# A change to a kernel

A Trainium2 kernel in raw Bass. Each change is traced through the code before it is run; then its result is given, and at the end why.

## The inputs

From the reference program:

~~~python
kernel_name = 'mk_adaln_ffn_d4_seqx_r8_ef7d70'
~~~

The reference program's inputs, by name, type and shape:

~~~text
x: float32 [4, 256, 256]
fside_BxSxS_0: float32 [4, 256, 256]
cond_512: float32 [4, 64]
L0_cond_w: float32 [256]
L0_cond_u: float32 [256]
L0_ffn_router_w: float32 [16, 256]
L0_ffn_w_gate: float32 [16, 256, 176]
L0_ffn_w_up: float32 [16, 256, 176]
L0_ffn_w_down: float32 [16, 176, 256]
L0_ffn_sh_gate: float32 [256, 704]
L0_ffn_sh_up: float32 [256, 704]
L0_ffn_sh_down: float32 [704, 256]
L0_ffn_sh_gate_w: float32 [256, 1]
L1_cond_w: float32 [256]
L1_cond_u: float32 [256]
L1_ffn_W_gate: float32 [16, 256]
L1_ffn_W_qkv: float32 [768, 256]
L2_cond_w: float32 [256]
L2_cond_u: float32 [256]
L2_ffn_weight: bfloat16 [256, 256]
L2_ffn_bias: bfloat16 [256]
L3_cond_w: float32 [256]
L3_cond_u: float32 [256]
L3_ffn_wg: float32 [256, 8]
L3_ffn_w1: float32 [8, 128, 256]
L3_ffn_w2: float32 [8, 256, 128]
~~~

## The kernel

This version passes the check below. Parts that the changes do not touch are left out, as marked.

~~~python
from contextlib import ExitStack
import numpy as np
import concourse.bass as bass
from concourse import mybir
from concourse.alu_op_type import AluOpType as ALU
F32 = mybir.dt.float32
F32R = mybir.dt.float32r
BF16 = mybir.dt.bfloat16
FP8 = mybir.dt.float8e4
ACT = mybir.ActivationFunctionType
AX = mybir.AxisListType
P = 128
LAYERS = 4
B, T, C, TE = 4, 256, 256, 64
N = B * T
CH = C // P
COLS = CH * N
HB = CH * B
PAIR = 2 * T
PAIRS = HB // 2
PAIR_ORDER = (0, 2, 1, 3)
Q4 = 512
TILES = N // P
E0, I_MOE, I_SH, K0 = 16, 176, 704, 4
GATES = E0 + 1
ROWS0 = E0 * I_MOE + I_SH
CHUNKS = -(-ROWS0 // (2 * P)) * 2
WCOLS = 2 * CH * P + C
RAWCOLS = WCOLS + P
# ... lines 30 to 35 stand in the diff
VGAP = 3 * HD
VW = 3 * VGAP + 2 * HD
GROUPS = 6
PCOLS = GROUPS * Q4
BLOCKS = 2 * B
CAP = 30.0
LOW = -3.0e38
def at_least(eng, sem, value):
    if isinstance(value, int) and value <= 0:
        return
    eng.wait_ge(sem, value)
def build(nc, a, out):
    ctx = ExitStack()
    with ctx:
        def sb(name, shape, dt=F32):
            return ctx.enter_context(nc.sbuf_tensor(name, shape, dt))
        def sem(name):
            return ctx.enter_context(nc.semaphore(name))
        bank = [ctx.enter_context(nc.psum_tensor(f"bank{i}", [P, Q4], F32)) for i in range(8)]
        x = sb("x", [P, COLS])
        f = sb("f", [P, COLS])
        mix = sb("mix", [P, LAYERS * COLS])
        sig = sb("sig", [P, 2, Q4])
# ... lines 59 to 85 left out
        identb = sb("identb", [P, P], BF16)
# ... lines 87 to 129 left out
        qs = sb1("qs", [P, HEADS // 2, N], F32R)
        negmask = sb1("negmask", [P, P], BF16)
# ... lines 132 to 135 left out
        keys_t = sb1("keys_t", [P, N], F32R)
        nmax = sb1("nmax", [P, 2, 2, HEADS // 2])
        nmx = sb1("nmx", [P, 2, 2, 2, HEADS // 2], F32R)
        nmx_t = sb1("nmx_t", [2 * HEADS, 2, P])
        pexp = [sb1(f"pexp{i}", [P, PCOLS]) for i in range(2)]
        rden = sb1("rden", [P // 2, Q4])
        yt = sb1("yt", [P, 2, T])
        own1.close()
        own2 = ExitStack()
        def sb2(name, shape, dt=F32):
            return own2.enter_context(nc.sbuf_tensor(name, shape, dt))
        xq = sb2("xq", [P, COLS], FP8)
        y2a = sb2("y2a", [P, 2, Q4], BF16)
        y2b = sb2("y2b", [P, 2, Q4], BF16)
        w3a_hi = sb2("w3a_hi", [P, CH, E3 * H3], F32R)
        w3a_lo = sb2("w3a_lo", [P, CH, E3 * H3], F32R)
        w3b_hi = sb2("w3b_hi", [P, E3, C], F32R)
# ... lines 153 to 161 stand in the diff
        w3b_raw = mix[:, 0:COLS].rearrange("p (e n) -> p e n", e=E3)
        ctx.enter_context(nc.allow_low_precision(reason="exact splits into float32r parts"))
        d_f = [sem("d_f0"), sem("d_f1")]
# ... lines 165 to 182 left out
        v_dscan = sem("v_dscan")
        v_nscan = sem("v_nscan")
        v_guard = sem("v_guard")
# ... lines 186 to 192 stand in the diff
        t_rout = sem("t_rout")
        v_r = sem("v_r")
        c_r = sem("c_r")
# ... lines 196 to 208 left out
        v_x = sem("v_x")
# ... lines 210 to 214 left out
        p_const = sem("p_const")
        d_spread = sem("d_spread")
        d_sel3 = sem("d_sel3")
        t_qc = sem("t_qc")
        c_qc = sem("c_qc")
# ... lines 220 to 226 stand in the diff
        v_red = sem("v_red")
        v_k1 = sem("v_k1")
        v_kst = sem("v_kst")
        v_val = sem("v_val")
        t_kt = sem("t_kt")
        c_kt = sem("c_kt")
        t_a = sem("t_a")
        v_nmax = sem("v_nmax")
        v_nmx = sem("v_nmx")
        t_nmx = sem("t_nmx")
# ... lines 237 to 241 left out
        t_pv = sem("t_pv")
        v_rden = sem("v_rden")
        v_y = sem("v_y")
# ... lines 245 to 256 left out
        v_h3 = sem("v_h3")
        c_h3 = sem("c_h3")
        v_h3lo = sem("v_h3lo")
        t_d3 = sem("t_d3")
# ... lines 261 to 282 left out
        def guard_den(v, st, part):
            cut = slice(part * T, (part + 1) * T)
            v.tensor_scalar(out=df[:, st, cut], in0=df[:, st, cut], scalar1=1e-8, scalar2=None,
                            op0=ALU.max).then_inc(v_guard, 1)
        def invert_den(v, st, part, quarter, k):
            cut = slice(part * T + quarter * P, part * T + (quarter + 1) * P)
            v.wait_ge(v_guard, 2 * k + part + 1)
            v.reciprocal(df[:, st, cut], df[:, st, cut]).then_inc(v_den, 1)
        def finish_mix(v, l, p, st, num):
            for j in range(2):
                cut = slice(j * T, (j + 1) * T)
# ... lines 294 to 296 left out
        def pool_dkv(g, l, p, st):
            g.tensor_tensor(out=dkv[:, st, :], in0=mixed(l, p * PAIR, PAIR), in1=f[:, p * PAIR:(p + 1) * PAIR],
                            op=ALU.mult).then_inc(p_dkv, 1)
        def pool_sums(g, l, p, st, k):
            g.wait_ge(v_dscan, 4 * (k + 1))
            g.tensor_tensor(out=df[:, st, :], in0=df[:, st, :], in1=db[:, st, :], op=ALU.add).then_inc(p_dsum, 1)
            g.wait_ge(c_ek, 2)
            g.wait_ge(p_dsum, k + 1)
            g.tensor_tensor(out=df[:, st, :], in0=df[:, st, :], in1=mixed(l, p * PAIR, PAIR), op=ALU.add).then_inc(p_den, 1)
            g.wait_ge(v_nscan, 4 * (k + 1))
            g.tensor_tensor(out=nf[:, st, :], in0=nf[:, st, :], in1=nb[:, st, :], op=ALU.add).then_inc(p_nsum, 1)
            g.wait_ge(p_nsum, k - PAIRS + 1)
            g.tensor_tensor(out=nf[:, st, :], in0=nf[:, st, :], in1=dkv[:, st, :], op=ALU.add).then_inc(p_num, 1)
        def chunk(i):
            return slice(PAIR_ORDER[i] * Q4, (PAIR_ORDER[i] + 1) * Q4)
        def of_batch(buf, b, layer=0):
            return buf[:, layer * COLS:(layer + 1) * COLS].rearrange("p (h n) -> p h n", h=CH)[:, :, b * T:(b + 1) * T]
        def halves(buf):
# ... lines 315 to 324 stand in the diff
        ALIST = [[(r, m, nm) for m in range(0, 8, nm) for r in range(2)] for nm in (4, 2)]
# ... lines 326 to 331 stand in the diff
            w = T if kc == 0 else P
            at = (0 if kc == 0 else 8 * T) + (r * 4 + m) * w
            return buf[k % 2][:, at:at + nm * w]
        def cond_dve(v, l, add):
            add(0)
            add(1)
            for i in range(5):
                if i < 4:
                    v.wait_ge(c_sig, 4 * l + i + 1)
                    v.wait_ge(v_mix, 8 * l + 8)
# ... lines 342 to 348 stand in the diff
                    v.wait_ge(c_shi, (4 if l == 1 else 8) + i)
                    v.tensor_tensor(out=s_lo[:, chunk(i - 1)], in0=s[:, chunk(i - 1)], in1=s_hi[:, chunk(i - 1)].bitcast(F32),
                                    op=ALU.subtract).then_inc(v_slo, 1)
        @block.sync
        def _(sp):
            sp.dma_start(temb[:, :, :], a["temb"].rearrange("(o b) t -> o b t", o=1).to_broadcast([P, B, TE])).then_inc(d_small, 16)
            sp.dma_start(wcol[:, :, :], a["w"]).then_inc(d_small, 16)
            sp.dma_start(ucol[:, :, :], a["u"]).then_inc(d_small, 16)
            for h in range(CH):
                sp.dma_start(f[:, h * N:(h + 1) * N], a["fT"][h * P:(h + 1) * P, :]).then_inc(d_f[h], 16)
# ... lines 359 to 387 left out
        def _(c):
# ... lines 389 to 393 left out
            for h in range(CH):
                cut = slice(h * N, (h + 1) * N)
                c.wait_ge(v_cap, 2 * h + 1)
                c.activation(ek[:, cut], ek[:, cut], ACT.Exp).then_inc(c_ek, 1)
                c.wait_ge(v_cap, 2 * h + 2)
                c.activation(mix[:, cut], mix[:, cut], ACT.Exp).then_inc(c_euk, 1)
            c.wait_ge(d_in, 32)
            for p in PAIR_ORDER:
                cut = slice(p * PAIR, (p + 1) * PAIR)
# ... lines 403 to 419 stand in the diff
                    if last and n == 1:
                        c.wait_ge(d_w1, 32)
                        c.activation(wq_hi[:, :, :], w1raw[:, :, 0:C], ACT.Copy).then_inc(c_w1, 1)
                        c.activation(wkv_hi[:, :, :], w1raw[:, :, C:3 * C], ACT.Copy).then_inc(c_w1, 1)
                    c.wait_ge(t_g, 4 * i + n + 1)
                    at_least(c, v_up, 4 * i + n - 1)
                    c.activation(sil[:, hf, :], bank[4][:, :], ACT.Silu).then_inc(c_sil, 1)
                    if first and n == 0:
                        for j in range(2):
                            c.wait_ge(t_rtr, j + 1)
                            c.activation(gate_t[:, j * Q4:(j + 1) * Q4], bank[7 - j][0:2 * GATES, :], ACT.Copy).then_inc(c_gate, 1)
                    if hf == 0 and not (last and ch == 1):
                        at_least(c, t_down, 4 * i + 2 * ch)
                        c.wait_ge(d_raw[1 - ch], 16 * (i + 1 + ch))
                        c.activation(whi[1 - ch][:, :], raw[:, 1 - ch, :], ACT.Copy).then_inc(c_whi, 1)
# ... lines 435 to 446 left out
            for n in range(4):
# ... lines 448 to 451 left out
                c.activation(qc_hi[:, n % 2, (n // 2) * Q4:(n // 2 + 1) * Q4], bank[5 + n % 2][:, :], ACT.Copy).then_inc(c_qc, 1)
            def key_copy(t):
                c.wait_ge(t_kt, t + 1)
                c.activation(keys_t[:, t * P:(t + 1) * P], bank[6 + t % 2][:, 0:P], ACT.Copy).then_inc(c_kt, 1)
            for t in range(TILES + 3):
                if t < TILES:
                    c.wait_ge(t_kv, t + 1)
                    at_least(c, v_red, t - 1)
# ... lines 460 to 467 stand in the diff
                c.wait_ge(t_nmx, t + 1)
                at_least(c, d_nmx[t % 2], 32 * (t // 2))
                c.activation(nmx_t[:, t % 2, :], bank[6][0:2 * HEADS, 0:P], ACT.Copy).then_inc(c_nmx, 1)
            for t in range(AHEAD):
                maxima(t)
            for k in range(BLOCKS):
                for gi in range(GROUPS):
                    g = k * GROUPS + gi
                    c.wait_ge(t_b, g + 1)
                    kc, r, m, nm = BLIST[gi]
                    at_least(c, t_pv, k - 1)
                    c.activation(p_at(pexp, k, kc, r, m, nm), bank[2 + g % 2][:, :], ACT.Exp, scale=HD ** -0.5).then_inc(c_p, 1)
                    if gi == 1 and k >= 1 and k + AHEAD - 1 < TILES:
# ... lines 481 to 487 stand in the diff
            c.activation(w3b_hi[:, :, :], w3b_raw, ACT.Copy).then_inc(c_w3, 1)
            for i in range(6):
                if i < 4:
                    q = PAIR_ORDER[i]
                    c.wait_ge(t_l2, i + 1)
                    at_least(c, v_x, 4 + TILES + i - 1)
                    c.activation(y2a[:, i % 2, :], bank[q][:, :], ACT.Copy, scale=scale2[:, 0:1]).then_inc(c_y2, 1)
# ... lines 495 to 501 left out
            def hidden3(n):
                c.wait_ge(t_h3, n + 1)
# ... lines 504 to 510 stand in the diff
            for j in range(2):
                c.wait_ge(t_rtr, 2 + j + 1)
                c.activation(gate3_t[:, j * Q4:(j + 1) * Q4], bank[7 - j][0:2 * E3, :], ACT.Copy).then_inc(c_gate, 1)
            for n in range(2 * E3):
# ... lines 515 to 522 stand in the diff
            v.tensor_reduce(out=tsum[:, :], in_=temb[:, :, :], op=ALU.add, axis=AX.X).then_inc(v_tf, 1)
            v.memset(db[:, :, T - 1::T], 0.0).then_inc(v_zero, 1)
            v.memset(nb[:, :, T - 1::T], 0.0).then_inc(v_zero, 1)
            for h in range(CH):
                cut = slice(h * N, (h + 1) * N)
                v.wait_ge(d_f[h], 16)
                v.tensor_scalar(out=ek[:, cut], in0=f[:, cut], scalar1=CAP, scalar2=None, op0=ALU.min).then_inc(v_cap, 1)
                if h == 0:
                    v.wait_ge(d_small, 48)
                v.tensor_scalar(out=mix[:, cut], in0=f[:, cut], scalar1=ucol[:, 0, h:h + 1], scalar2=CAP,
                                op0=ALU.add, op1=ALU.min).then_inc(v_cap, 1)
            v.wait_ge(c_tf, 1)
            v.tensor_scalar(out=tdecay[:, :], in0=tf[:, :], scalar1=0.5, scalar2=0.5, op0=ALU.mult, op1=ALU.add).then_inc(v_tf, 1)
            for h in range(CH):
                v.tensor_scalar(out=tmul[:, h, :], in0=tf[:, :], scalar1=0.2, scalar2=0.8, op0=ALU.mult, op1=ALU.add).then_inc(v_tf, 1)
# ... lines 538 to 543 left out
            for k in range(PAIRS + 1):
# ... lines 545 to 552 left out
                if k >= 1:
# ... lines 554 to 560 left out
                    v.wait_ge(v_den, 4 * k)
                    v.wait_ge(t_num, k)
                    finish_mix(v, 0, p, (k - 1) % 2, bank[(k - 1) % 2])
# ... lines 564 to 570 stand in the diff
                    v.tensor_scalar(out=mix[:, l * COLS + h * N:l * COLS + (h + 1) * N], in0=f[:, cut],
                                    scalar1=ucol[:, l, h:h + 1], scalar2=CAP, op0=ALU.add, op1=ALU.min).then_inc(v_cap, 1)
            v.wait_ge(c_shi, PAIRS)
            v.tensor_tensor(out=s_lo[:, COLS - PAIR:COLS], in0=s[:, COLS - PAIR:COLS], in1=s_hi[:, COLS - PAIR:COLS].bitcast(F32),
                            op=ALU.subtract).then_inc(v_slo, 1)
            v.wait_ge(t_rout, 1)
            lg = bank[7][:, :].rearrange("p (t e) -> p t e", t=TILES)[:, :, 0:E0]
            v.tensor_reduce(out=rmax[:, :], in_=lg, op=ALU.max, axis=AX.X).then_inc(v_r, 1)
            v.wait_ge(v_r, 1)
            v.tensor_tensor(out=prob[:, :, 0:E0], in0=lg, in1=rmax[:, :].unsqueeze(2).to_broadcast([P, TILES, E0]),
                            op=ALU.subtract).then_inc(v_r, 1)
            v.memset(prob[:, :, E0:EP], -1.0).then_inc(v_r, 1)
            v.wait_ge(c_r, 1)
            v.tensor_reduce(out=rsum[:, :], in_=prob[:, :, 0:E0], op=ALU.add, axis=AX.X).then_inc(v_r, 1)
# ... lines 585 to 617 left out
            def body(i, wkv):
                l, p, k = wkv if wkv else (0, 0, 0)
                st = p % 2
                for n in range(4):
                    ch, hf = n // 2, n % 2
# ... lines 623 to 661 left out
            def queries_low(n):
                cut = slice((n // 2) * Q4, (n // 2 + 1) * Q4)
# ... lines 664 to 680 left out
            v.tensor_tensor(out=prob[:, :, 0:HEADS], in0=prob[:, :, 0:HEADS],
                            in1=rsum[:, :].unsqueeze(2).to_broadcast([P, TILES, HEADS]), op=ALU.mult).then_inc(v_r, 1)
            v.wait_ge(v_r, R0 + 6)
            v.tensor_reduce(out=rmax[:, :], in_=prob[:, :, 0:HEADS], op=ALU.max, axis=AX.X).then_inc(v_r, 1)
# ... lines 685 to 692 left out
            v.tensor_tensor(out=repl[:, :, 0:HEADS], in0=repl[:, :, 0:HEADS], in1=prob[:, :, 0:HEADS],
                            op=ALU.not_equal).then_inc(v_k1, 1)
            v.wait_ge(v_k1, TILES + 1)
# ... lines 696 to 703 stand in the diff
                v.wait_ge(v_red, t + 1)
                at_least(v, t_kt, t - 1)
                v.tensor_copy(kst[:, u, :, 0:REP:2, :],
                              kv1[:, u, 0, :].unsqueeze(1).unsqueeze(1).to_broadcast([P, 2, 2, HD])).then_inc(v_kst, 1)
                v.tensor_scalar(out=vals[:, t, VGAP:VGAP + HD], in0=kv1[:, u, 1, :], scalar1=rmax[:, t:t + 1], scalar2=None,
                                op0=ALU.mult).then_inc(v_val, 1)
# ... lines 710 to 745 stand in the diff
            for k in range(CH):
# ... lines 747 to 764 stand in the diff
            for b in range(1, B):
                peak_of(b)
            v.wait_ge(v_peak, 6)
            v.tensor_reduce(out=peak2[:, 0:1], in_=peak[:, 0:CH * B], op=ALU.max, axis=AX.X).then_inc(v_peak, 1)
            v.tensor_reduce(out=peak2[:, 1:2], in_=peak[:, CH * B:CH * B + CH], op=ALU.max, axis=AX.X).then_inc(v_peak, 1)
# ... lines 770 to 772 left out
            v.reciprocal(peakinv[:, :], peakall[:, :]).then_inc(v_peak, 1)
            v.tensor_tensor(out=scale2[:, :], in0=peakall[:, 0:1], in1=peakall[:, 1:2], op=ALU.mult).then_inc(v_peak, 1)
            v.wait_ge(v_peak, 11)
            v.tensor_scalar(out=w2q[:, :, :], in0=w2in[:, :, :], scalar1=peakinv[:, 1:2], scalar2=None,
                            op0=ALU.mult, saturate=False).then_inc(v_wq2, 1)
# ... lines 778 to 808 left out
            v.reciprocal(rsum[:, :], rsum[:, :]).then_inc(v_r, 1)
            v.wait_ge(v_r, R3 + 6)
            v.tensor_tensor(out=prob[:, :, 0:E3], in0=prob[:, :, 0:E3],
                            in1=rsum[:, :].unsqueeze(2).to_broadcast([P, TILES, E3]), op=ALU.mult).then_inc(v_r, 1)
            v.wait_ge(v_r, R3 + 7)
            v.tensor_scalar(out=gates[:, :, 0:E3], in0=prob[:, :, 0:E3], scalar1=1.0, scalar2=None, op0=ALU.add).then_inc(v_r, 1)
            v.wait_ge(v_r, R3 + 8)
            v.tensor_tensor(out=gates[:, :, 0:E3], in0=gates[:, :, 0:E3], in1=prob[:, :, 0:E3], op=ALU.subtract).then_inc(v_r, 1)
            v.wait_ge(v_r, R3 + 9)
            v.tensor_tensor(out=gates[:, :, 0:E3], in0=gates[:, :, 0:E3], in1=repl[:, :, 0:E3], op=ALU.mult).then_inc(v_r, 1)
            v.wait_ge(v_r, R3 + 10)
            v.tensor_copy(gsplit3[:, :, 0, :], gates[:, :, 0:E3]).then_inc(v_r, 1)
            v.wait_ge(v_r, R3 + 11)
            v.tensor_tensor(out=gsplit3[:, :, 1, :], in0=gates[:, :, 0:E3], in1=gsplit3[:, :, 0, :].bitcast(F32),
                            op=ALU.subtract).then_inc(v_r, 1)
# ... lines 824 to 833 stand in the diff
                v.tensor_tensor(out=x[:, chunk(i)], in0=bank[PAIR_ORDER[i]][:, :], in1=x[:, chunk(i)], op=ALU.add).then_inc(v_x, 1)
        @block.gpsimd
        def _(g):
# ... lines 837 to 840 left out
            for k, p in enumerate(PAIR_ORDER):
                cut = slice(p * PAIR, (p + 1) * PAIR)
                g.wait_ge(c_ek, p // 2 + 1)
                g.tensor_tensor(out=ekv[:, cut], in0=ek[:, cut], in1=f[:, cut], op=ALU.mult).then_inc(p_ekv, 1)
# ... lines 845 to 851 left out
            for k, p in enumerate(PAIR_ORDER[:-1]):
                cut = slice(p * PAIR, (p + 1) * PAIR)
# ... lines 854 to 895 left out
            g.memset(kst[:, :, :, REP - 1, 0:2].bitcast(F32), 1.0).then_inc(p_const, 1)
            g.memset(vals[:, :, :], 0.0).then_inc(p_id, 1)
            g.wait_ge(p_id, 5)
            g.memset(vals[:, :, 2 * VGAP + HD:2 * VGAP + 2 * HD], 1.0).then_inc(p_const, 1)
            for t in range(TILES):
# ... lines 901 to 904 left out
                g.tensor_tensor(out=kv4, in0=kv4,
                                in1=repl[:, t, 0:HEADS].unsqueeze(1).unsqueeze(3).to_broadcast([P, 2, HEADS, HD]),
                                op=ALU.mult).then_inc(p_kv, 1)
            for i in range(BLOCKS * GROUPS):
                kc, r, m, nm = BLIST[i % GROUPS]
                g.wait_ge(c_p, i + 1)
# ... lines 911 to 916 stand in the diff
            g.wait_ge(c_w3, 1)
            g.tensor_tensor(out=w3a_lo[:, :, :], in0=w3a_raw, in1=w3a_hi[:, :, :].bitcast(F32), op=ALU.subtract).then_inc(p_w3, 1)
            g.wait_ge(c_w3, 2)
            g.tensor_tensor(out=w3b_lo[:, :, :], in0=w3b_raw, in1=w3b_hi[:, :, :].bitcast(F32), op=ALU.subtract).then_inc(p_w3, 1)
        @block.tensor
        def _(t):
            mm = nc.tensor.matmul
            t.wait_ge(p_id, 2)
            rv = bank[7][:, :].rearrange("p (t e) -> p t e", t=TILES)
            for k in range(PAIRS + 1):
                if k < PAIRS:
                    t.wait_ge(p_dkv, k + 1)
                    t.wait_ge(v_nscan, 4 * (k + 1))
                    at_least(t, v_mix, 2 * (k - 1))
                    mm(bank[k % 2][:, :], ident[:, :], dkv[:, k % 2, :], start=True, stop=False)
# ... lines 932 to 938 stand in the diff
                            last = mm(rv[:, i, 0:GATES], s[:, h * N + i * P:h * N + (i + 1) * P], rw[:, h, :],
                                      start=(h == 0), stop=(h == CH - 1))
            last.then_inc(t_rout, 1)
            t.wait_ge(p_slo, 3)
            t.wait_ge(v_slo, 1)
            def down(slot, hf, n_done, first, last):
                t.wait_ge(c_hhi, n_done)
                t.wait_ge(v_hlo, n_done)
                for ch in range(CH):
                    cols = slice(2 * CH * P + ch * P, 2 * CH * P + (ch + 1) * P)
# ... lines 949 to 953 left out
            def body(i, first, final=False):
                for n in range(4):
                    ch, hf = n // 2, n % 2
# ... lines 957 to 968 left out
                    if first and n == 0:
                        t.wait_ge(v_r, R0)
                        for j in range(2):
                            for q in range(4):
                                last = nc.tensor.transpose(bank[7 - j][0:2 * GATES, q * P:(q + 1) * P],
                                                           gsplit[:, 4 * j + q, :, :].rearrange("p a e -> p (a e)").bitcast(F32),
                                                           ident[:, :])
                            last.then_inc(t_rtr, 1)
                        t.wait_ge(c_gate, 2)
                    at_least(t, v_hid, 4 * i + n)
                    mm(bank[6][:, :], whi[ch][0:2 * GATES, WCOLS:RAWCOLS], gate_t[:, hf * Q4:(hf + 1) * Q4],
                       start=True, stop=True).then_inc(t_cb, 1)
                    if not (first and n == 0):
                        down((ch - 1 + hf) % 2, 1 - hf, 4 * i + n, first and n in (1, 2), final and n == 3)
            body(0, True)
            with t.Fori(1, HALF_IT - 1) as i:
                body(i, False)
# ... lines 986 to 992 stand in the diff
                        m = mm(r[:, i, 0:width], s[:, k * N + i * P:k * N + (i + 1) * P], w[:, k, :],
                               start=(k == 0), stop=(k == CH - 1))
                if j == 1:
                    m.then_inc(t_rout, 1)
            def key_rows(i):
                t.wait_ge(v_kst, 2 * i + 2)
                at_least(t, c_kt, i - 1)
# ... lines 1000 to 1005 left out
            for n in range(4):
# ... lines 1007 to 1009 left out
                at_least(t, v_qc, n - 1)
                w = slice((n % 2) * P, (n % 2 + 1) * P)
                for k in range(CH):
                    r = slice(k * N + (n // 2) * Q4, k * N + (n // 2 + 1) * Q4)
                    mm(bank[5 + n % 2][:, :], wq_hi[:, k, w], s_hi[:, r], start=(k == 0), stop=False)
                    mm(bank[5 + n % 2][:, :], wq_hi[:, k, w], s_lo[:, r], start=False, stop=False)
# ... lines 1016 to 1021 stand in the diff
                    for k in range(CH):
                        r = slice(k * N + i * P, k * N + (i + 1) * P)
                        mm(bank[i % 2][:, :], s_hi[:, r], wkv_hi[:, k, :], start=(k == 0), stop=False)
                        mm(bank[i % 2][:, :], s_lo[:, r], wkv_hi[:, k, :], start=False, stop=False)
                        last = mm(bank[i % 2][:, :], s_hi[:, r], wkv_lo[:, k, :], start=False, stop=(k == CH - 1))
                    last.then_inc(t_kv, 1)
                if i == 1:
                    t.wait_ge(v_qc, 4)
                if 1 <= i <= TILES:
# ... lines 1031 to 1057 stand in the diff
                nc.tensor.transpose(bank[6][0:2 * HEADS, 0:P], nmx[:, i % 2, :, :, :].rearrange("p r a m -> p (r a m)").bitcast(F32),
                                    ident[:, :]).then_inc(t_nmx, 1)
            def scores(g):
                k = g // GROUPS
                kc, r, m, nm = BLIST[g % GROUPS]
                m0 = (k % 2) * 4 + m
                at = (k // 2) * T
                rows = slice(r * HROWS, (r + 1) * HROWS)
                at_least(t, c_p, g - 1)
                mm(bank[2 + g % 2][:, :].rearrange("p (m q) -> p m q", m=nm), keys_t[rows, at + kc * P:at + (kc + 1) * P],
                   qs[rows, m0:m0 + nm, at + kc * P:at + T], start=True, stop=True).then_inc(t_b, 1)
            def times_values(k, part):
                jobs = [(0, 0), (1, 0), (1, 1), (1, 2), (1, 3), (0, 1), (0, 2), (0, 3)]
                if part == 0:
                    t.wait_ge(p_sel, GROUPS * (k + 1))
                    t.wait_ge(v_val, 2 * (k // 2) + 2)
                    t.wait_ge(p_const, 4)
                    at_least(t, v_y, 2 * (k - 1))
                for n in range(part * len(jobs) // 5, (part + 1) * len(jobs) // 5):
                    kc, j = jobs[n]
                    w = T - kc * P
                    weights = p_at(pexp, k, kc, j % 2, 0, 4).rearrange("p (g m q) -> p g m q", g=2, m=2)[:, :, j // 2, :]
                    values = vals[:, 2 * (k // 2) + kc, VGAP - j * HD:VGAP - j * HD + P]
                    last = mm(bank[k % 2][:, :].rearrange("p (g q) -> p g q", g=2)[:, :, T - w:T], values, weights,
# ... lines 1082 to 1092 stand in the diff
                    t.wait_ge(d_nmx[0], 32 * (k // 2 + 1))
                    t.wait_ge(d_nmx[1], 32 * (k // 2 + 1))
                for gi in range(GROUPS):
                    if k < BLOCKS:
                        scores(k * GROUPS + gi)
                    if k + AHEAD < TILES:
                        for ai in ASTEPS[(k + AHEAD) % 2][gi]:
                            scores_for_maxima(k + AHEAD, ai)
                    if gi == 1 and k >= 1 and k + AHEAD - 1 < TILES:
                        maxima_rows(k + AHEAD - 1)
# ... lines 1103 to 1105 left out
            for i, q in enumerate(PAIR_ORDER):
                t.wait_ge(v_xq, 2 if i < 2 else 4)
                for k in range(CH):
                    last = mm(bank[q][:, :], w2q[:, k, (q // 2) * P:(q // 2 + 1) * P],
# ... lines 1110 to 1113 left out
            def hidden3(n):
                e, hf = n // 2, n % 2
# ... lines 1116 to 1130 left out
            for j in range(2):
                for i in range(4):
                    last = nc.tensor.transpose(bank[7 - j][0:2 * E3, i * P:(i + 1) * P],
                                               gsplit3[:, 4 * j + i, :, :].rearrange("p a e -> p (a e)").bitcast(F32), ident[:, :])
                last.then_inc(t_rtr, 1)
            t.wait_ge(c_gate, 4)
            def down3(n):
                t.wait_ge(c_h3, n + 1)
                t.wait_ge(v_h3lo, n + 1)
                e, hf = n // 2, n % 2
# ... lines 1141 to 1149 stand in the diff
                if n + LEAD3 < 2 * E3:
# ... lines 1151 to 1158 stand in the diff
    cm = lambda v: np_.ascontiguousarray(np_.asarray(v).reshape(N, C).T)
    g = {k: np_.asarray(v) for k, v in inputs.items()}
    a = {"xT": cm(g["x"]), "fT": cm(g["fside_BxSxS_0"]), "temb": g["cond_512"]}
    for n in ("w", "u"):
        a[n] = np_.ascontiguousarray(np_.stack([g[f"L{l}_cond_{n}"].reshape(CH, P) for l in range(LAYERS)]).transpose(2, 0, 1))
    a["router"] = np_.ascontiguousarray(np_.concatenate([g["L0_ffn_router_w"].T, g["L0_ffn_sh_gate_w"]], axis=1))
    def rows(e, sh):
# ... lines 1166 to 1210 left out
~~~

## The check

Each version is built for the chip and then run in the instruction-level simulator with its race detector on. The run must end, and the outputs must be finite and agree with the reference within bounds. A version can fail by a data race, a semaphore race, a deadlock, NaN or inf, wrong values, a read of memory that it has not written, or a refusal by the build. The simulator fills memory that was never written with NaN and refuses most reads of bytes that still belong to an earlier tile.

## Change 1, to the kernel above

~~~diff
--- before.py
+++ after.py
@@ -30,6 +30,7 @@
 HEADS, HD = 16, 16
 E3, H3, K3 = 8, 128, 4
 LEAD3 = 4
+HID3 = 3
 ACT3 = LEAD3 + 2
 REP = 4
 HROWS = REP * HD
@@ -153,9 +154,9 @@
         w3b_lo = sb2("w3b_lo", [P, E3, C], F32R)
         sel3 = sb2("sel3", [2 * E3, E3, P], F32R)
         act3 = sb2("act3", [P, ACT3, Q4])
-        hid3 = sb2("hid3", [P, 2, Q4])
-        hid3_hi = sb2("hid3_hi", [P, 2, Q4], F32R)
-        hid3_lo = sb2("hid3_lo", [P, 2, Q4], F32R)
+        hid3 = sb2("hid3", [P, HID3, Q4])
+        hid3_hi = sb2("hid3_hi", [P, HID3, Q4], F32R)
+        hid3_lo = sb2("hid3_lo", [P, HID3, Q4], F32R)
         gate3_t = sb2("gate3_t", [2 * E3, N], F32R)
         own2.close()
         w3a_raw = f[:, :].rearrange("p (k n) -> p k n", k=CH)
@@ -186,7 +187,7 @@
         v_den = sem("v_den")
         v_mix = sem("v_mix")
         c_sig = sem("c_sig")
-        v_s = sem("v_s")
+        s_ready = sem("s_ready")
         c_shi = sem("c_shi")
         v_slo = sem("v_slo")
         p_slo = sem("p_slo")
@@ -220,7 +221,6 @@
         v_qc = sem("v_qc")
         t_qs = sem("t_qs")
         c_qs = sem("c_qs")
-        v_qs = sem("v_qs")
         t_kv = sem("t_kv")
         c_kv = sem("c_kv")
         p_kv = sem("p_kv")
@@ -315,10 +315,10 @@
             return buf.rearrange("p (h n) -> p h n", h=CH)
         def sigmoid_of(c, l, i):
             c.wait_ge(v_x, (i + 1) if l == 1 else 4 + TILES + i + 1)
-            c.wait_ge(v_s, 4 * l + i - 1)
+            c.wait_ge(s_ready, 4 * l + i - 1)
             c.activation(sig[:, i % 2, :], x[:, chunk(i)], ACT.Sigmoid).then_inc(c_sig, 1)
         def high_of(c, l, i):
-            c.wait_ge(v_s, 4 * l + i + 1)
+            c.wait_ge(s_ready, 4 * l + i + 1)
             c.activation(s_hi[:, chunk(i)], s[:, chunk(i)], ACT.Copy).then_inc(c_shi, 1)
         R0 = 33
         R3 = R0 + 9
@@ -326,6 +326,7 @@
         BLIST = [(kc, r, m, nm) for kc, nm in ((0, 2), (1, 4)) for m in range(0, 4, nm) for r in range(2)]
         AHEAD = 3
         ASTEPS = [[[0], [1], [2], [3], [], []], [[0, 1], [2, 3], [4], [5], [6], [7]]]
+        EARLY = {5: [(0, gi) for gi in range(4)], 6: [(1, gi) for gi in range(4)], 7: [(1, gi) for gi in range(4, 8)]}
         def a_before(t):
             return sum(len(ALIST[i % 2]) for i in range(t))
         def p_at(buf, k, kc, r, m, nm):
@@ -342,7 +343,7 @@
                     if l == 3:
                         v.wait_ge(v_xq, 4)
                     v.tensor_tensor(out=s[:, chunk(i)], in0=sig[:, i % 2, :],
-                                    in1=mix[:, l * COLS + chunk(i).start:l * COLS + chunk(i).stop], op=ALU.mult).then_inc(v_s, 1)
+                                    in1=mix[:, l * COLS + chunk(i).start:l * COLS + chunk(i).stop], op=ALU.mult).then_inc(s_ready, 1)
                 if i < 2:
                     add(i + 2)
                 if i >= 1:
@@ -403,17 +404,20 @@
                 c.activation(s[:, cut], x[:, cut], ACT.Sigmoid).then_inc(c_sig, 1)
             for k, p in enumerate(PAIR_ORDER):
                 cut = slice(p * PAIR, (p + 1) * PAIR)
-                c.wait_ge(v_s, k + 1)
+                c.wait_ge(s_ready, k + 1)
                 c.activation(s_hi[:, cut], s[:, cut], ACT.Copy).then_inc(c_shi, 1)
             c.wait_ge(d_raw[0], 16)
             c.activation(whi[0][:, :], raw[:, 0, :], ACT.Copy).then_inc(c_whi, 1)
-            for l in range(1, LAYERS):
+            def exp_euk(l):
                 c.wait_ge(v_cap, 2 * CH + 2 * l)
                 c.activation(mixed(l, 0, COLS), mixed(l, 0, COLS), ACT.Exp).then_inc(c_euk, 1)
+            exp_euk(1)
             c.wait_ge(v_r, 2)
             c.activation(prob[:, :, 0:E0], prob[:, :, 0:E0], ACT.Exp).then_inc(c_r, 1)
             c.wait_ge(t_rout, 1)
             c.activation(rsg[:, :], bank[7][:, :].rearrange("p (t e) -> p t e", t=TILES)[:, :, E0], ACT.Exp, scale=-1.0).then_inc(c_r, 1)
+            exp_euk(2)
+            exp_euk(3)
             def body(i, first, last):
                 for n in range(4):
                     ch, hf = n // 2, n % 2
@@ -460,8 +464,9 @@
                     c.activation(kvs[:, t % 2, :], bank[t % 2][:, :], ACT.Copy).then_inc(c_kv, 1)
                 if 1 <= t <= TILES:
                     u = t - 1
-                    c.wait_ge(t_qs, 2 * u + 1)
-                    c.activation(qs[:, u % 4 * 2, (u // 4) * Q4:(u // 4 + 1) * Q4], bank[2][:, :], ACT.Copy).then_inc(c_qs, 1)
+                    for j in range(2):
+                        c.wait_ge(t_qs, 2 * u + j + 1)
+                        c.activation(qs[:, u % 4 * 2 + j, (u // 4) * Q4:(u // 4 + 1) * Q4], bank[2 + j][:, :], ACT.Copy).then_inc(c_qs, 1)
                 if t >= 3:
                     key_copy(t - 3)
             def maxima(t):
@@ -481,7 +486,7 @@
                         maxima(k + AHEAD - 1)
             for b in range(B):
                 c.wait_ge(v_x, 4 + 2 * b + 2)
-                c.wait_ge(v_s, 8 + b - 1)
+                c.wait_ge(s_ready, 8 + b - 1)
                 c.activation(halves(sig[:, b % 2, :]), of_batch(x, b), ACT.Sigmoid).then_inc(c_sig, 1)
             c.wait_ge(d_w3, 32)
             c.activation(w3a_hi[:, :, :], w3a_raw, ACT.Copy).then_inc(c_w3, 1)
@@ -504,7 +509,7 @@
                 at_least(c, v_h3, n - ACT3 + 1)
                 c.activation(act3[:, n % ACT3, :], bank[4 + n % 2][:, :], ACT.Relu).then_inc(c_act3, 1)
             for n in range(LEAD3):
-                if n == 2:
+                if n == 1:
                     c.wait_ge(v_r, R3 + 3)
                     c.activation(prob[:, :, 0:E3], prob[:, :, 0:E3], ACT.Exp).then_inc(c_r, 1)
                 hidden3(n)
@@ -515,8 +520,8 @@
                 if n + LEAD3 < 2 * E3:
                     hidden3(n + LEAD3)
                 c.wait_ge(v_h3, n + 1)
-                at_least(c, t_d3, n - 1)
-                c.activation(hid3_hi[:, n % 2, :], hid3[:, n % 2, :], ACT.Copy).then_inc(c_h3, 1)
+                at_least(c, t_d3, n - HID3 + 1)
+                c.activation(hid3_hi[:, n % HID3, :], hid3[:, n % HID3, :], ACT.Copy).then_inc(c_h3, 1)
         @block.vector
         def _(v):
             v.wait_ge(d_small, 48)
@@ -564,7 +569,7 @@
                     cut = slice(p * PAIR, (p + 1) * PAIR)
                     v.wait_ge(v_mix, 2 * k)
                     v.wait_ge(c_sig, k)
-                    v.tensor_tensor(out=s[:, cut], in0=s[:, cut], in1=mix[:, cut], op=ALU.mult).then_inc(v_s, 1)
+                    v.tensor_tensor(out=s[:, cut], in0=s[:, cut], in1=mix[:, cut], op=ALU.mult).then_inc(s_ready, 1)
             for l in range(1, LAYERS):
                 for h in range(CH):
                     cut = slice(h * N, (h + 1) * N)
@@ -696,8 +701,24 @@
             v.wait_ge(p_const, 4)
             queries_low(2)
             queries_low(3)
+            def maxima_of(t, gi):
+                r, m, nm = ALIST[t % 2][gi]
+                v.wait_ge(t_a, a_before(t) + gi + 1)
+                v.tensor_reduce(out=nmax[:, t % 2, r, m:m + nm], in_=bank[4 + r][:, :].rearrange("p (m k) -> p m k", m=nm),
+                                op=ALU.max, axis=AX.X, negate=True).then_inc(v_nmax, 1)
+            def maxima_parts(t):
+                v.wait_ge(v_nmax, a_before(t + 1))
+                at_least(v, t_nmx, t - 1)
+                v.tensor_copy(nmx[:, t % 2, :, 0, :], nmax[:, t % 2, :, :]).then_inc(v_nmx, 1)
+                v.wait_ge(v_nmx, 2 * t + 1)
+                v.tensor_tensor(out=nmx[:, t % 2, :, 1, :], in0=nmax[:, t % 2, :, :], in1=nmx[:, t % 2, :, 0, :].bitcast(F32),
+                                op=ALU.subtract).then_inc(v_nmx, 1)
             for t in range(TILES):
                 u = t % 2
+                for tile, gi in EARLY.get(t, ()):
+                    maxima_of(tile, gi)
+                    if gi == len(ALIST[tile % 2]) - 1:
+                        maxima_parts(tile)
                 v.wait_ge(p_kv, t + 1)
                 v.tensor_reduce(out=kv1[:, u, :, :], in_=kvs[:, u, :].rearrange("p (a h d) -> p a d h", a=2, h=HEADS),
                                 op=ALU.add, axis=AX.X).then_inc(v_red, 1)
@@ -710,36 +731,28 @@
                 v.wait_ge(v_kst, 2 * t + 1)
                 v.tensor_tensor(out=kst[:, u, :, 1, :], in0=kv1[:, u, 0, :].unsqueeze(1).to_broadcast([P, 2, HD]),
                                 in1=kst[:, u, :, 0, :].bitcast(F32), op=ALU.subtract).then_inc(v_kst, 1)
-                v.wait_ge(t_qs, 2 * t + 2)
-                v.tensor_copy(qs[:, t % 4 * 2 + 1, (t // 4) * Q4:(t // 4 + 1) * Q4], bank[3][:, :]).then_inc(v_qs, 1)
-            def maxima_of(t, gi):
-                r, m, nm = ALIST[t % 2][gi]
-                v.wait_ge(t_a, a_before(t) + gi + 1)
-                v.tensor_reduce(out=nmax[:, t % 2, r, m:m + nm], in_=bank[4 + r][:, :].rearrange("p (m k) -> p m k", m=nm),
-                                op=ALU.max, axis=AX.X, negate=True).then_inc(v_nmax, 1)
-            def maxima_parts(t):
-                v.wait_ge(v_nmax, a_before(t + 1))
-                at_least(v, t_nmx, t - 1)
-                v.tensor_copy(nmx[:, t % 2, :, 0, :], nmax[:, t % 2, :, :]).then_inc(v_nmx, 1)
-                v.wait_ge(v_nmx, 2 * t + 1)
-                v.tensor_tensor(out=nmx[:, t % 2, :, 1, :], in0=nmax[:, t % 2, :, :], in1=nmx[:, t % 2, :, 0, :].bitcast(F32),
-                                op=ALU.subtract).then_inc(v_nmx, 1)
-            def block_end(k):
+            def block_end(k, step):
                 acc = bank[k % 2]
-                v.wait_ge(t_pv, k + 1)
-                v.reciprocal(rden[:, :], acc[P // 2:P, :]).then_inc(v_rden, 1)
-                v.wait_ge(v_rden, k + 1)
-                for j in range(2):
-                    v.tensor_tensor(out=yt[j * P // 2:(j + 1) * P // 2, k % 2, :], in0=acc[0:P // 2, j * T:(j + 1) * T],
-                                    in1=rden[:, j * T:(j + 1) * T], op=ALU.mult).then_inc(v_y, 1)
-                cut = slice((k % 2) * N + (k // 2) * T, (k % 2) * N + (k // 2 + 1) * T)
-                v.wait_ge(v_y, 2 * k + 2)
-                v.tensor_tensor(out=x[:, cut], in0=yt[:, k % 2, :], in1=x[:, cut], op=ALU.add).then_inc(v_x, 1)
+                if step == 0:
+                    v.wait_ge(t_pv, k + 1)
+                j = step // 2 if step < 3 else 1
+                cols = slice(j * T, (j + 1) * T)
+                if step % 2 == 0:
+                    v.reciprocal(rden[:, cols], acc[P // 2:P, cols]).then_inc(v_rden, 1)
+                else:
+                    v.wait_ge(v_rden, 2 * k + j + 1)
+                    v.tensor_tensor(out=yt[j * P // 2:(j + 1) * P // 2, k % 2, :], in0=acc[0:P // 2, cols],
+                                    in1=rden[:, cols], op=ALU.mult).then_inc(v_y, 1)
+                if step == 3:
+                    cut = slice((k % 2) * N + (k // 2) * T, (k % 2) * N + (k // 2 + 1) * T)
+                    v.wait_ge(v_y, 2 * k + 2)
+                    v.tensor_tensor(out=x[:, cut], in0=yt[:, k % 2, :], in1=x[:, cut], op=ALU.add).then_inc(v_x, 1)
             def peak_of(b):
                 v.wait_ge(c_sig, 8 + b + 1)
                 v.wait_ge(v_mix, 24)
-                v.tensor_tensor(out=of_batch(s, b), in0=halves(sig[:, b % 2, :]), in1=of_batch(mix, b, 2), op=ALU.mult).then_inc(v_s, 1)
-                v.wait_ge(v_s, 8 + b + 1)
+                if b == B - 1:
+                    v.tensor_tensor(out=of_batch(s, b), in0=halves(sig[:, b % 2, :]), in1=of_batch(mix, b, 2), op=ALU.mult).then_inc(s_ready, 1)
+                v.wait_ge(s_ready, 8 + b + 1)
                 v.tensor_reduce(out=peak[:, CH * b:CH * (b + 1)], in_=of_batch(s, b), op=ALU.max, axis=AX.X,
                                 apply_absolute_value=True).then_inc(v_peak, 1)
             v.wait_ge(d_w23, 48)
@@ -747,18 +760,18 @@
                 v.tensor_reduce(out=peak[:, CH * B + k:CH * B + k + 1], in_=w2in[:, k, :], op=ALU.max, axis=AX.X,
                                 apply_absolute_value=True).then_inc(v_peak, 1)
             v.tensor_copy(b2[:, :], b2in[:, :]).then_inc(v_wq2, 1)
-            for t in range(AHEAD):
-                for gi in range(len(ALIST[t % 2])):
-                    maxima_of(t, gi)
-                maxima_parts(t)
+            for gi in range(len(ALIST[0])):
+                maxima_of(AHEAD - 1, gi)
+            maxima_parts(AHEAD - 1)
             for k in range(BLOCKS + 2):
                 for gi in range(GROUPS):
                     if k + AHEAD < TILES:
                         for ai in ASTEPS[(k + AHEAD) % 2][gi]:
                             maxima_of(k + AHEAD, ai)
-                    if gi == 1 and k >= 2:
-                        block_end(k - 2)
-                        if k == BLOCKS:
+                    if 1 <= gi <= 3 and k >= 2:
+                        for step in ((0,), (1, 2), (3,))[gi - 1]:
+                            block_end(k - 2, step)
+                        if k == BLOCKS and gi == 3:
                             peak_of(0)
                 if k + AHEAD < TILES:
                     maxima_parts(k + AHEAD)
@@ -824,10 +837,10 @@
             for n in range(2 * E3):
                 v.wait_ge(c_act3, n + 1)
                 v.wait_ge(t_cb3, n + 1)
-                v.tensor_tensor(out=hid3[:, n % 2, :], in0=bank[6 + n % 2][:, :], in1=act3[:, n % ACT3, :], op=ALU.mult).then_inc(v_h3, 1)
+                v.tensor_tensor(out=hid3[:, n % HID3, :], in0=bank[6 + n % 2][:, :], in1=act3[:, n % ACT3, :], op=ALU.mult).then_inc(v_h3, 1)
                 v.wait_ge(c_h3, n + 1)
-                at_least(v, t_d3, n - 1)
-                v.tensor_tensor(out=hid3_lo[:, n % 2, :], in0=hid3[:, n % 2, :], in1=hid3_hi[:, n % 2, :].bitcast(F32),
+                at_least(v, t_d3, n - HID3 + 1)
+                v.tensor_tensor(out=hid3_lo[:, n % HID3, :], in0=hid3[:, n % HID3, :], in1=hid3_hi[:, n % HID3, :].bitcast(F32),
                                 op=ALU.subtract).then_inc(v_h3lo, 1)
             for i in range(4):
                 v.wait_ge(t_d3, 2 * E3 - (1 if i < 2 else 0))
@@ -911,6 +924,10 @@
                 d = p_at(pexp, i // GROUPS, kc, r, m, nm).rearrange("p (m q) -> p m q", m=nm)[:, :, 0:P]
                 g.affine_select(out=d, in_=d, compare_op=ALU.is_ge, fill=0.0, base=0,
                                 pattern=[[0, 2 if kc == 0 else 4], [1, P]], channel_multiplier=-1).then_inc(p_sel, 1)
+            for b in range(B - 1):
+                g.wait_ge(c_sig, 8 + b + 1)
+                g.wait_ge(v_mix, 24)
+                g.tensor_tensor(out=of_batch(s, b), in0=halves(sig[:, b % 2, :]), in1=of_batch(mix, b, 2), op=ALU.mult).then_inc(s_ready, 1)
             g.wait_ge(v_peak, 8)
             g.partition_all_reduce(peakall[:, :], peak2[:, :], channels=P, reduce_op=bass.bass_isa.ReduceOp.max).then_inc(p_peak, 1)
             g.dma_start(sel3[:, :, :], a["sel3"]).then_inc(d_sel3, 16)
@@ -932,7 +949,7 @@
                     mm(bank[k % 2][:, :], ident[:, :], nf[:, k % 2, :], start=False, stop=False)
                     mm(bank[k % 2][:, :], ident[:, :], nb[:, k % 2, :], start=False, stop=True).then_inc(t_num, 1)
                 if k in (PAIRS - 1, PAIRS):
-                    t.wait_ge(v_s, 2 if k < PAIRS else 4)
+                    t.wait_ge(s_ready, 2 if k < PAIRS else 4)
                     t.wait_ge(d_in, 32)
                     for i in range(4 * (k - PAIRS + 1), 4 * (k - PAIRS + 2)):
                         for h in range(CH):
@@ -986,7 +1003,7 @@
             body(HALF_IT - 1, False, True)
             down(1, 1, 4 * HALF_IT, False, True)
             def router(bk, w, width, n_s, j):
-                t.wait_ge(v_s, n_s - 2 * (1 - j))
+                t.wait_ge(s_ready, n_s - 2 * (1 - j))
                 r = bank[bk][:, :].rearrange("p (t e) -> p t e", t=TILES)
                 for i in range(4 * j, 4 * j + 4):
                     for k in range(CH):
@@ -1016,6 +1033,18 @@
                     last = mm(bank[5 + n % 2][:, :], wq_lo[:, k, w], s_hi[:, r], start=False, stop=(k == CH - 1))
                 last.then_inc(t_qc, 1)
             t.wait_ge(d_spread, 16)
+            def scores_for_maxima(i, gi):
+                r, m0, nm = ALIST[i % 2][gi]
+                kw = P * (i % 2 + 1)
+                bk = bank[4 + r][:, :].rearrange("p (m k) -> p m k", m=nm)
+                at_least(t, v_nmax, a_before(i) + gi - 1)
+                mm(bk[:, :, kw - P:kw], identb[:, :], negmask[:, :].unsqueeze(1).to_broadcast([P, nm, P]),
+                   start=True, stop=False, skip_group_check=True)
+                rows = slice(r * HROWS, (r + 1) * HROWS)
+                for m in range(m0, m0 + nm):
+                    last = mm(bk[:, m - m0, :], qs[rows, m, i * P:(i + 1) * P], keys_t[rows, (i // 2) * T:(i // 2) * T + kw],
+                              start=False, stop=(m == m0 + nm - 1), skip_group_check=True)
+                last.then_inc(t_a, 1)
             for i in range(TILES + 2):
                 if i < TILES:
                     at_least(t, c_kv, i - 1)
@@ -1031,27 +1060,21 @@
                     for j in range(2):
                         m = (i - 1) % 4 * 2 + j
                         cols = slice(((i - 1) // 4) * Q4, ((i - 1) // 4 + 1) * Q4)
-                        at_least(t, (c_qs, v_qs)[j], i - 1)
+                        at_least(t, c_qs, 2 * (i - 2) + j + 1 if i >= 2 else 0)
                         mm(bank[2 + j][:, :], spread[:, 0, m % 4, :], qc_hi[:, m // 4, cols], start=True, stop=False)
                         mm(bank[2 + j][:, :], spread[:, 1, m % 4, :], qc_lo[:, m // 4, cols], start=False, stop=True).then_inc(t_qs, 1)
                 if i >= 2:
                     key_rows(i - 2)
+                if i in EARLY:
+                    if i == min(EARLY):
+                        t.wait_ge(c_qs, 8)
+                        t.wait_ge(c_kt, 2)
+                        t.wait_ge(p_const, 2)
+                    for tile, gi in EARLY[i]:
+                        scores_for_maxima(tile, gi)
             t.wait_ge(c_kt, TILES)
-            t.wait_ge(c_qs, TILES)
-            t.wait_ge(v_qs, TILES)
+            t.wait_ge(c_qs, 2 * TILES)
             t.wait_ge(p_const, 2)
-            def scores_for_maxima(i, gi):
-                r, m0, nm = ALIST[i % 2][gi]
-                kw = P * (i % 2 + 1)
-                bk = bank[4 + r][:, :].rearrange("p (m k) -> p m k", m=nm)
-                at_least(t, v_nmax, a_before(i) + gi - 1)
-                mm(bk[:, :, kw - P:kw], identb[:, :], negmask[:, :].unsqueeze(1).to_broadcast([P, nm, P]),
-                   start=True, stop=False, skip_group_check=True)
-                rows = slice(r * HROWS, (r + 1) * HROWS)
-                for m in range(m0, m0 + nm):
-                    last = mm(bk[:, m - m0, :], qs[rows, m, i * P:(i + 1) * P], keys_t[rows, (i // 2) * T:(i // 2) * T + kw],
-                              start=False, stop=(m == m0 + nm - 1), skip_group_check=True)
-                last.then_inc(t_a, 1)
             def maxima_rows(i):
                 t.wait_ge(v_nmx, 2 * i + 2)
                 at_least(t, c_nmx, i)
@@ -1082,11 +1105,10 @@
                               start=(n == 0), stop=(n == len(jobs) - 1), skip_group_check=True)
                 if part == 4:
                     last.then_inc(t_pv, 1)
-            for i in range(AHEAD):
-                for gi in range(len(ALIST[i % 2])):
-                    scores_for_maxima(i, gi)
-                if i >= 1:
-                    maxima_rows(i - 1)
+            maxima_rows(0)
+            maxima_rows(1)
+            for gi in range(len(ALIST[0])):
+                scores_for_maxima(AHEAD - 1, gi)
             maxima_rows(AHEAD - 1)
             for k in range(BLOCKS + 1):
                 if k % 2 == 0 and k < BLOCKS:
@@ -1141,9 +1163,9 @@
                 for ch in range(CH):
                     cols = slice(ch * P, (ch + 1) * P)
                     o = bank[2 * ch + hf][:, :]
-                    mm(o, w3b_hi[:, e, cols], hid3_hi[:, hf, :], start=(e == 0), stop=False)
-                    mm(o, w3b_hi[:, e, cols], hid3_lo[:, hf, :], start=False, stop=False)
-                    m = mm(o, w3b_lo[:, e, cols], hid3_hi[:, hf, :], start=False, stop=(e == E3 - 1))
+                    mm(o, w3b_hi[:, e, cols], hid3_hi[:, n % HID3, :], start=(e == 0), stop=False)
+                    mm(o, w3b_hi[:, e, cols], hid3_lo[:, n % HID3, :], start=False, stop=False)
+                    m = mm(o, w3b_lo[:, e, cols], hid3_hi[:, n % HID3, :], start=False, stop=(e == E3 - 1))
                 m.then_inc(t_d3, 1)
             for n in range(2 * E3):
                 e, hf = n // 2, n % 2
@@ -1151,8 +1173,9 @@
                     hidden3(n + LEAD3)
                 at_least(t, v_h3, n - 1)
                 mm(bank[6 + hf][:, :], sel3[:, e, :], gate3_t[:, hf * Q4:(hf + 1) * Q4], start=True, stop=True).then_inc(t_cb3, 1)
-                if n >= 1:
-                    down3(n - 1)
+                if n >= 2:
+                    down3(n - 2)
+            down3(2 * E3 - 2)
             down3(2 * E3 - 1)
 OUT_SHAPE = (B, T, C)
 def lay_out(np_, inputs):
~~~

### Trace

1. Hunks, in order.
- `HID3 = 3`; `hid3`, `hid3_hi`, `hid3_lo` go from 2 to 3 slots (own2, 2 KiB more each).
- `v_s` becomes `s_ready` in the semaphore list, `sigmoid_of`, `high_of`, `cond_dve`, ScalarE, VectorE and TensorE; `v_qs` is deleted.
- New `EARLY`: score maxima of tiles 0 and 1 (banks 4, 5, `t_a`, `v_nmax`) move into the key/value loop.
- `exp_euk(2)` and `exp_euk(3)` move behind two router activations.
- ScalarE copies banks 2 and 3 into `qs`, with `c_qs` counting 16.
- The ScalarE exp of layer 3's router moves from n == 2 to n == 1.
- `hid3` indices and `t_d3` waits change.
- `block_end` splits into four steps over gi 1..3; `v_rden` counts two per block.
- `peak_of` multiplies only for b = 3; GpSimd multiplies b = 0..2.
- `down3` trails by two trips.

2. Renames. Every printed use of `v_s` and `v_qs` in the base lies in a changed hunk. Left-out lines cannot be checked for leftovers, and nothing printed shows one.

3. `qs` copies. Tensor trip i handles u = i-1 and waits `c_qs` at `2 * (i - 2) + j + 1`. For i = 2, j = 0 this is 1, the copy of u = 0 from bank 2; for i = 8, j = 1 it is 14, the copy of u = 6 from bank 3. ScalarE waits `t_qs` 2u+j+1, in the order the tensor increments. The removed vector copy took its `t_qs` wait along, and no printed vector line still needs it. The final wait of 16 equals 8 tiles times 2.

4. Are the operands ready at i = 5? Tile 0 reads `qs` m 0..7, columns 0..127, and tile 1 columns 128..255. The copies of u = 0..3 fill m 0..7 over columns 0..511, which is exactly `c_qs` 8. Keys 0..255 need key copies 0 and 1, hence `c_kt` 2. `negmask` has `p_const` 2, the wait the old code used. ScalarE meanwhile writes `qs` columns from 512 and later key columns, which are disjoint.

5. Are banks 4 and 5 free there? Bank 5 last held qc n = 2; trip i = 1 waits `t.wait_ge(v_qc, 4)`, and `queries_low` comes before the vector tile loop. Bank 4 held the earlier FFN's values, which ScalarE copied with Silu before this phase. Key rows use 6 and 7, kv uses 0 and 1, and the query spread uses 2 and 3. The left-out router call does not show its bank, but `key_rows` waits on `v_kst`, which follows the router selection through `p_kv`.

6. Can the interleaving lock? At i = 5 the tensor waits `c_qs` 8 and `c_kt` 2, both produced in ScalarE's t = 4 trip. That trip needs `t_kv` 5, `t_qs` 8, `v_red` 3 and `t_kt` 2, all supplied by tensor trips up to 4 and vector t = 2. Score gi = 2 needs `v_nmax` 1, from vector t = 5 at its start; vector t = 4 needs `p_kv` 5 and `t_kt` 3, from earlier trips. At i = 6, gi = 3 needs `v_nmax` 6; vector t = 5 first needs `t_kt` 4, which `key_rows(3)` gave at i = 5. At i = 7, gi = 7 needs `v_nmax` 10; vector t = 6 needs `t_kt` 5, given at i = 6. `key_rows(7)` at i = 9 needs `v_kst` 16 and vector t = 7 needs only `t_kt` 6. No cycle forms.

7. The remaining maxima: the tensor issues rows 0 and 1, then tile 2's four scores at `t_a` 13..16, matching `a_before(2)` = 12. `maxima_parts(2)` waits `t_nmx` 1, and row 0 is transposed first. `maxima_rows(1)` waits `c_nmx` 1, which ScalarE's `maxima(0)` gives without vector help. Bank 6 is free after `c_kt` 8.

8. `block_end`: steps 0..3 give j = 0, 0, 1, 1. `v_rden` waits are 2k+1 and 2k+2; `v_y` still rises by two, each after its column half. Step 0 of the next block overwrites `rden` after the `v_y` 2k+2 wait of step 3. The tensor's `v_y` 2(k-1) still means that both halves of the same bank were read.

9. Does `s_ready` have two racing producers? VectorE makes 1..8. ScalarE passes `high_of` at 8 before the batch sigmoids, so GpSimd, gated by `c_sig` 9, 10, 11, adds 9..11 strictly after. VectorE adds 12 in `peak_of(3)`, after `peak_of(2)` waited for 11. Every threshold has one possible producer.

10. Data of that move. ScalarE overwrites `sig` slot 0 for b = 2 at `s_ready` 9 and slot 1 for b = 3 at 10; layer 3 waits 11 and 12. `mix` layer 2 is covered by `g.wait_ge(v_mix, 24)`. Layer 1's readers of `s` precede attention, and `v_x` 6 gates the first sigmoid. Operands are fp32 in SBUF; the Trainium skill bars GpSimd from PSUM. GpSimd reaches them after 48 selects, which need no `peak_of`, so VectorE stopping in `peak_of(0)` at k = 8 is harmless.

11. Three `hid3` slots: `t_d3` must reach n-2, so `down3(n-3)` is complete before reuse. VectorE reuses `hid3` after having waited `c_h3` for older trips. Tensor trip n runs `down3(n-2)`, needing `c_h3` n-1; ScalarE trip n-2 needs `t_d3` n-4, supplied at trip n-3. Trip 15 does 13, then 14 and 15 follow. `bank[6 + hf]` keeps its `v_h3` n-1 wait.

12. Exp moves. `exp_euk(2)` now waits behind `v_r` 2 and `t_rout` 1, which depend on layer 0 only. The n == 1 exp needs layer 3's router on TensorE no later than hidden product 2, because product 3 needs the second Relu. The tensor lines for that order are left out; the question stays open.

13. Space: `hid3` adds 6 KiB to own2, around 76 KiB by its printed list. Own1 holds `qs` 32, `pexp` 24, `keys_t` 4 and more, but its total is partly unseen. Only `hid3*` and `gate3_t` move, and all of them are written after attention.

14. Nothing printed fails. The riskiest new access is the early score read of `qs` and `keys_t`, closed by `t.wait_ge(c_qs, 8)` and `t.wait_ge(c_kt, 2)`; the shared `s_ready` is closed by the wait for 11 in `peak_of(2)`. A remaining doubt is the unseen router order in step 12. The forecast is a pass.

Verdict before the run: it passes the check (chance of passing: 82 in 100).

### Result

The version passed the check.

## Why change 1 passed

A near version deadlocked:

~~~text
DeadlockException: Deadlock detected!
simulate(): machine quiescent with 22 timeline(s) still parked — deadlock:
  core 0 I-102: parked on SemWait { wait: SyncWait { sync_type: semaphore, id: 174, ant_name: Some("c_nmx"), wait_mode: sem_ge_imm, wait_value: Some(2), wait_reg: None }, receive_overhead_ns: 0 }
  core 0 I-1539: parked on SemWait { wait: SyncWait { sync_type: semaphore, id: 170, ant_name: Some("t_a"), wait_mode: sem_ge_imm, wait_value: Some(13), wait_reg: None }, receive_overhead_ns: 7 }
[cut]
~~~

From that version to this one (the hunks that bear on the fault; 10 others are left out):

~~~diff
--- before.py
+++ after.py
@@ -327,5 +327,5 @@
         AHEAD = 3
         ASTEPS = [[[0], [1], [2], [3], [], []], [[0, 1], [2, 3], [4], [5], [6], [7]]]
-        EARLY = {5: [(0, gi) for gi in range(4)], 6: [(1, gi) for gi in range(4)]}
+        EARLY = {5: [(0, gi) for gi in range(4)], 6: [(1, gi) for gi in range(4)], 7: [(1, gi) for gi in range(4, 8)]}
         def a_before(t):
             return sum(len(ALIST[i % 2]) for i in range(t))
~~~

The easiest place to break was the early score list. `ALIST` has 4 entries for an even tile and 8 for an odd one, so `a_before(2)` is 12. The entry `7: [(1, gi) for gi in range(4, 8)]` issues tile 1's last four scores, and its gi 7 makes VectorE call `maxima_parts(1)`, which fires only at `gi == len(ALIST[tile % 2]) - 1`.

The near version lacks that entry. `t_a` stops at 4 + 4 = 8, `v_nmax` stops at 8, and `maxima_parts(1)` is never issued, so `v_nmx` stays at 2. TensorE in `maxima_rows(1)` needs `v_nmx` 4 and likely parks there before tile 2's scores; its line is cut from the message. VectorE in `maxima_of(AHEAD - 1, 0)` waits for `t_a` 12 + 0 + 1 = 13, which is the wait of I-1539. I-102 waits for `c_nmx` 2, the copy of tile 1's row that ScalarE cannot make; it is likely the DMA of that row, whose code is left out.

The deciding rule comes from the code: a wait counts every earlier tile's increments, so the list must issue all 12. The 10 other hunks of that diff are not printed, so this account assumes that they leave these waits and counts as they stand in the code above. A repeat with only this entry removed was not run.

On a chip. No chip run of this version is shown, and a pass in the simulator leaves that open.

The trace in hindsight. Steps 6 and 7 decided it: step 6 follows tile 1 through gi 7 with `v_nmax` 10, and step 7 puts tile 2 at `t_a` 13..16 after 12. Neither says outright that entry 7 completes tile 1 and triggers `maxima_parts(1)`, without which `maxima_rows(1)` never gets `v_nmx` 4. The result settles, for the simulator, step 12's doubt about the layer 3 router's place on TensorE and step 13's unseen own1 total. Steps 2, 5, 9, 12 and 13 rested partly on left-out lines: leftover names, the router's bank, the calls of `high_of`, TensorE's order and own1's size.

To carry over. When part of a counted sequence moves into an earlier loop through a table, add up the table's entries against the totals that later waits assume, and check that the last entry which triggers a follow-up step is in the table.
